# A change to a kernel

A Trainium2 kernel in raw Bass for eight cores. Each change is traced through the code before it is run; then its result is given, and at the end why.

## The inputs

The reference program's inputs, by name, type and shape, before any split over the cores:

~~~text
x: float32 [2, 2048, 512]
ctx_1024: float32 [2, 77, 512]
mask_SxS_ik1: int32 [2048, 2048]
mask_BxS2_ik0: int32 [2, 77]
L0_xattn_q_w: float32 [512, 512]
L0_xattn_q_b: float32 [512]
L0_xattn_k_w: float32 [512, 512]
L0_xattn_k_b: float32 [512]
L0_xattn_v_w: float32 [512, 512]
L0_xattn_v_b: float32 [512]
L0_xattn_o_w: float32 [512, 512]
L0_xattn_o_b: float32 [512]
L0_xattn_cq_w: float32 [512, 512]
L0_xattn_cq_b: float32 [512]
L0_xattn_ck_w: float32 [512, 512]
L0_xattn_ck_b: float32 [512]
L0_xattn_cv_w: float32 [512, 512]
L0_xattn_cv_b: float32 [512]
L0_xattn_co_w: float32 [512, 512]
L0_xattn_co_b: float32 [512]
L0_xattn_lin1_w: float32 [512, 2048]
L0_xattn_lin1_b: float32 [2048]
L0_xattn_lin2_w: float32 [2048, 512]
L0_xattn_lin2_b: float32 [512]
L0_xattn_ln1_g: float32 [512]
L0_xattn_ln1_b: float32 [512]
L0_xattn_ln2_g: float32 [512]
L0_xattn_ln2_b: float32 [512]
L0_xattn_ln3_g: float32 [512]
L0_xattn_ln3_b: float32 [512]
L1_xattn_Wq: float32 [512, 1024]
L1_xattn_bq: float32 [1024]
L1_xattn_Wk: float32 [512, 1024]
L1_xattn_bk: float32 [1024]
L1_xattn_Wv: float32 [512, 1024]
L1_xattn_bv: float32 [1024]
L1_xattn_Wo: float32 [1024, 512]
L1_xattn_bo: float32 [512]
L1_xattn_gamma: float32 [512]
L1_xattn_beta: float32 [512]
~~~

## The kernel

This version passes the check below. Parts that the changes do not touch are left out, as marked.

~~~python
from contextlib import ExitStack
import concourse.bass as bass
from concourse import mybir
F32 = mybir.dt.float32
F32R = mybir.dt.float32r
BF16 = mybir.dt.bfloat16
I32 = mybir.dt.int32
ALU = mybir.AluOpType
ACT = mybir.ActivationFunctionType
AX = mybir.AxisListType
CORES = 8
P = 128
B, S, D = 2, 2048, 512
SHARE = B * S // CORES
PER_BATCH = S // SHARE
T = SHARE // P
# ... lines 17 to 28 left out
EPS = 1e-5
# ... lines 30 to 46 left out
        self.at, self.fills, self.turn, self.last = {}, [0] * 8, 0, [None] * 8
# ... lines 48 to 83 left out
class Ring:
# ... lines 85 to 88 left out
    def add(self, name, src, is_split, done, pieces=None):
# ... lines 90 to 112 left out
    def load(self, sp, name):
        u = self.index[name]
        if u >= 2:
            _, s, done, _ = self.units[u - 2]
# ... lines 117 to 122 left out
    def round(self, eng, name, parts=range(KC), copy=False):
        u = self.index[name]
        s = self.units[u][1]
        if 0 in parts and s >= 2:
            eng.wait_ge(*[x for x in self.units if x[1] == s - 2][0][2])
        for c in parts:
# ... lines 129 to 134 left out
    def rest(self, eng, name, parts=range(KC)):
        u = self.index[name]
        s = self.units[u][1]
        for c in parts:
# ... lines 139 to 154 left out
class Core:
    def __init__(self, nc, ctx, a, out):
# ... lines 157 to 160 left out
        self.banks = Banks(psum, self.sem("bank_ready"), [self.sem(f"bank{b}_read") for b in range(8)])
    def sem(self, name):
        return self.ctx.enter_context(self.nc.semaphore(name))
# ... lines 164 to 170 left out
    def at(self, name, kb, shape, dt=F32):
# ... lines 172 to 237 left out
        for (what, part), lag in late:
            if i >= lag and (i - lag) % 4 == 0 and (i - lag) // 4 < T:
                yield what, ((i - lag) // 4, part)
class Setup:
    def __init__(self, k):
# ... lines 243 to 247 left out
        self.made = k.sem("constants_made")
        self.columns_in, self.context_in = k.sem("columns_in"), k.sem("context_in")
# ... lines 250 to 270 left out
class Choice:
    def __init__(self, k, setup):
# ... lines 273 to 279 left out
        self.mask_in = [k.sem(f"mask{b}_in") for b in range(NB)]
        self.row_in, self.first_in = k.sem("window_row_in"), k.sem("first_row_in")
        self.bias_made = k.sem("window_bias_made")
        self.seen, self.step = k.sem("mask_seen"), k.sem("choice_step")
# ... lines 284 to 309 left out
    def vector_decide(self, dve):
# ... lines 311 to 313 left out
        dve.scalar_tensor_tensor(self.bad[:, 1:2], self.bad[:, 0:1], 0.0, self.least[:, NB:NB + 1], ALU.is_equal,
                                 ALU.add).then_inc(self.step, 1)
        dve.wait_ge(self.step, 2)
        dve.scalar_tensor_tensor(self.bad[:, 0:1], self.least[:, NB + 1:NB + 2], 0.0, self.bad[:, 1:2],
                                 ALU.not_equal, ALU.add).then_inc(self.step, 1)
# ... lines 319 to 337 left out
class Projections:
    def __init__(self, k, setup, choice):
# ... lines 340 to 349 left out
        self.x_in = [k.sem(f"own_x{c}_in") for c in range(KC)]
        self.wx_in = k.sem("window_x_in")
        self.x_hi, self.x_split = k.sem("own_x_hi"), k.sem("own_x_split")
        self.wx_hi, self.wx_split = k.sem("window_x_hi"), k.sem("window_x_split")
        self.q_hi, self.k_hi = k.sem("q_hi"), k.sem("k_hi")
        self.v_row_in = k.sem("v_row_in")
        self.rows_one = k.sem("stack_rows_one")
        self.stacks_in = [k.sem(f"stacks{j}_in") for j in range(JH)]
# ... lines 358 to 369 left out
    def stack(self, sp, name, dst, parts, j):
        for part, h in enumerate(parts):
# ... lines 372 to 439 left out
    def vector_chunk(self, dve, name, hi_done, o):
# ... lines 441 to 444 left out
        dve.scalar_tensor_tensor(self.nat[name][1][:, o, :], k.banks.bank(f"{name}{o}")[:, 0:width],
                                 self.setup.columns[:, col:col + 1], self.nat[name][0][:, o, :].bitcast(F32),
                                 ALU.add, ALU.subtract).then_inc(k.banks.read_of(f"{name}{o}"), 1)
# ... lines 448 to 459 left out
    def vector_v(self, dve, t):
# ... lines 461 to 463 left out
        dve.tensor_tensor(self.v[:, t, :], k.banks.bank(f"v{t}"), self.v_row[:, :], ALU.add).then_inc(
            k.banks.read_of(f"v{t}"), 1)
class Context:
    def __init__(self, k, setup, name, heads, hd, k_units, v_units, kb, row_kb, raw_kb):
        self.k, self.setup, self.name, self.hd = k, setup, name, hd
        self.raw = {unit: k.at(f"{unit}_raw", kb8, [P, KC, BANK]) for unit, kb8 in raw_kb.items()}
        self.raw_in = {unit: k.sem(f"{unit}_raw_in") for unit in self.raw}
# ... lines 471 to 477 left out
        self.row_in = k.sem(f"{name}_v_row_in")
# ... lines 479 to 519 left out
    def vector_k(self, dve, units=None):
        banks = self.k.banks
        for u in units or range(len(self.k_units)):
# ... lines 523 to 525 left out
            dve.tensor_tensor(self.keys[:, u * KC:(u + 1) * KC, :],
                              banks.bank(name)[:, 0:KC * CTX].rearrange("p (o n) -> p o n", n=CTX),
                              self.setup.columns[:, col:col + KC].unsqueeze(2).to_broadcast([P, KC, CTX]),
                              ALU.add).then_inc(banks.read_of(name), 1)
    def vector_v(self, dve):
        banks = self.k.banks
        dve.wait_ge(self.row_in, 16)
        for u in range(len(self.v_units)):
            name = f"{self.name}_v{u}"
            dve.wait_ge(banks.ready, banks.made(name))
            dve.tensor_tensor(self.v[:, u * BANK:(u + 1) * BANK], banks.bank(name)[0:CTX, :],
                              self.row[:, u * BANK:(u + 1) * BANK], ALU.add).then_inc(banks.read_of(name), 1)
class Attention:
    SCALE = float(HD0) ** -0.5
    def __init__(self, k, setup, proj, choice, context):
        self.k, self.setup, self.proj, self.choice, self.context = k, setup, proj, choice, context
        self.weights = [k.at(f"weights{c}", 84 + 8 * c, [P, KC, SHARE]) for c in range(WT)]
        self.both = k.at("weights_added", 108, [P, KC, SHARE])
# ... lines 544 to 548 left out
        self.one = k.keep("inverse_sums", [P, T, KC])
        self.rows_in = [k.sem(f"most_rows{j}_in") for j in range(JH)]
        self.added, self.weighed = k.sem("weights_added"), k.sem("weighed")
        self.repeated = k.sem("inverse_repeated")
        self.hi_done, self.split = k.sem("att_hi"), k.sem("att_split")
        self.out = proj.nat["q"]
        banks = k.banks
        for what, n in attention_order():
# ... lines 557 to 582 left out
        for what, n in attention_order():
# ... lines 584 to 753 left out
    def gpsimd_add(self, pool, j, o):
# ... lines 755 to 758 left out
        pool.tensor_tensor(self.both[:, o, :], self.weights[0][:, o, :], self.weights[1][:, o, :],
                           ALU.add).then_inc(self.added, 1)
class AllKeys:
    SCALE = Attention.SCALE
    def __init__(self, k, setup, proj):
# ... lines 764 to 772 left out
        self.banks = Banks(k.banks.psum, k.sem("all_ready"), [k.sem(f"all_bank{b}_read") for b in range(8)])
# ... lines 774 to 777 left out
        for n in range(len(self.units)):
            self.banks.plan([f"s{n}_{b}" for b in range(NB)] + [f"t{n}_{b}" for b in range(NB)] + [f"o{n}"])
        self.w_in, self.x_in, self.row_in, self.mask_in = (k.sem(f"all_{n}_in") for n in ("w", "x", "v_row", "mask"))
        self.biased, self.lowest, self.exped, self.inverted, self.normed, self.hi_done = (
            k.sem(f"all_{n}") for n in ("mask_bias_made", "lowest", "exp_done", "inverted", "normed", "hi_done"))
# ... lines 783 to 798 left out
    def tensor(self, pe):
# ... lines 800 to 813 left out
        for n, (qt, o, j) in enumerate(self.units):
            rows = slice(j * HD0, (j + 1) * HD0)
            for b in range(NB):
                pe.matmul(banks.claim(pe, f"s{n}_{b}"), self.q[rows, o, qt * P:(qt + 1) * P],
                          self.keys[rows, o, b * KEYS:(b + 1) * KEYS], start=True, stop=True).then_inc(
                              banks.ready, 1)
            for b in range(NB):
                out = banks.claim(pe, f"t{n}_{b}")
                pe.wait_ge(self.normed, n + 1)
                for c in range(KT):
                    first = b * KEYS + c * P
                    last = pe.transpose(out[:, c * P:(c + 1) * P], self.weights[:, first:first + P], ident[:, :])
                last.then_inc(banks.ready, 1)
            out = banks.claim(pe, f"o{n}")
            for b in range(NB):
                pe.wait_ge(banks.read_of(f"t{n}_{b}"), banks.drained(f"t{n}_{b}"))
            h = o * JH + j
            for c in range(S // P):
                last = pe.matmul(out[o * HD0:(o + 1) * HD0, 0:P], self.v[:, c, h * HD0:(h + 1) * HD0],
                                 self.weights_t[:, c, :], start=c == 0, stop=c == S // P - 1)
            last.then_inc(banks.ready, 1)
    def wait_done(self, eng):
        last = f"o{len(self.units) - 1}"
        eng.wait_ge(self.banks.read_of(last), self.banks.drained(last))
    def scalar(self, act):
        banks = self.banks
        for n, (qt, o, j) in enumerate(self.units):
            act.wait_ge(self.lowest, n + 1)
            act.activation(self.weights[:, :], self.weights[:, :], ACT.Exp, bias=self.low[:, :], scale=-1.0,
                           accum_out=self.sum[:, :]).then_inc(self.exped, 1)
            rows = slice(o * HD0, (o + 1) * HD0)
            act.wait_ge(banks.ready, banks.made(f"o{n}"))
            act.activation(self.out[0][rows, j, qt * P:(qt + 1) * P], banks.bank(f"o{n}")[rows, 0:P],
                           ACT.Copy).then_inc(self.hi_done, 1)
    def vector(self, dve):
        banks = self.banks
        dve.wait_ge(self.row_in, 16)
        for n, (name, b) in enumerate(self.jobs):
            for i in range(4):
                src = banks.bank(f"p{n}{i}")
                dve.wait_ge(banks.ready, banks.made(f"p{n}{i}"))
                if name == "v":
                    ins = dve.tensor_tensor(self.v[:, b * KT + i, :], src, self.v_row[:, :], ALU.add)
                else:
                    dst = self.q[:, i, :] if name == "q" else self.keys[:, i, b * KEYS:(b + 1) * KEYS]
                    col = COLUMN[name] + i
                    ins = dve.tensor_scalar(dst, src, self.setup.columns[:, col:col + 1], None, ALU.add)
                ins.then_inc(banks.read_of(f"p{n}{i}"), 1)
        for n, (qt, o, j) in enumerate(self.units):
            if o == 0 and j == 0:
                dve.wait_ge(self.mask_in, 16 * (qt + 1))
                dve.tensor_scalar(self.bias[:, :], self.mask[:, :, :].rearrange("p b n -> p (b n)"), 0.0, -BIG,
                                  ALU.not_equal, ALU.mult).then_inc(self.biased, 1)
                dve.wait_ge(self.biased, qt + 1)
            for b in range(NB):
                dve.wait_ge(banks.ready, banks.made(f"s{n}_{b}"))
                cols = slice(b * KEYS, (b + 1) * KEYS)
                dve.tensor_tensor_reduce(self.weights[:, cols], banks.bank(f"s{n}_{b}"), self.bias[:, cols],
                                         -self.SCALE, 3.0e38, ALU.add, ALU.min, self.lows[:, b:b + 1]).then_inc(
                                             banks.read_of(f"s{n}_{b}"), 1)
            for b in range(NB):
                dve.wait_ge(banks.read_of(f"s{n}_{b}"), banks.drained(f"s{n}_{b}"))
            dve.tensor_reduce(self.low[:, :], self.lows[:, :], AX.X, ALU.min).then_inc(self.lowest, 1)
            dve.wait_ge(self.exped, n + 1)
            dve.reciprocal(self.inverse[:, :], self.sum[:, :]).then_inc(self.inverted, 1)
            dve.wait_ge(self.inverted, n + 1)
            dve.tensor_scalar(self.weights[:, :], self.weights[:, :], self.inverse[:, :], None, ALU.mult).then_inc(
                self.normed, 1)
            for b in range(NB):
                dve.wait_ge(banks.ready, banks.made(f"t{n}_{b}"))
                dve.tensor_copy(self.weights_t[:, b * KT:(b + 1) * KT, :], banks.bank(f"t{n}_{b}").rearrange(
                    "p (c q) -> p c q", q=P)).then_inc(banks.read_of(f"t{n}_{b}"), 1)
            rows, cols = slice(o * HD0, (o + 1) * HD0), slice(qt * P, (qt + 1) * P)
            dve.wait_ge(self.hi_done, n + 1)
            dve.tensor_tensor(self.out[1][rows, j, cols], banks.bank(f"o{n}")[rows, 0:P],
                              self.out[0][rows, j, cols].bitcast(F32), ALU.subtract).then_inc(
                                  banks.read_of(f"o{n}"), 1)
class Tail:
    def __init__(self, k, setup, name, stream, rows, xt):
        self.k, self.setup, self.name, self.x, self.rows, self.xt = k, setup, name, stream, rows, xt
        self.stats = k.stats
        self.mean_var, self.var_eps, self.rstd = k.mean_var, k.var_eps, k.rstd
# ... lines 896 to 903 stand in the diff
    def xn(self, t):
# ... lines 905 to 911 stand in the diff
            sp.dma_start(row[:, :], self.k.a[f"{self.name}_{src}"].partition_broadcast(P)).then_inc(self.rows_in, 16)
    def pool_bias(self, pool, t, before=None):
        pool.wait_ge(self.rows_in, 48)
        if before:
            pool.wait_ge(self.k.banks.ready, self.k.banks.made(before.xn(t)))
        pool.tensor_tensor(self.x[:, t, :], self.x[:, t, :], self.rows[0][:, :], ALU.add).then_inc(self.biased, 1)
    def vector(self, dve, t):
        self.vector_sum(dve, t)
        self.vector_norm(dve, t)
    def vector_sum(self, dve, t):
        banks, x = self.k.banks, self.x[:, t, :]
        dve.wait_ge(self.biased, t + 1)
        dve.wait_ge(banks.ready, banks.made(self.y(t)))
        dve.tensor_tensor(x, banks.bank(self.y(t)), x, ALU.add).then_inc(banks.read_of(self.y(t)), 1)
        dve.wait_ge(banks.read_of(self.y(t)), banks.drained(self.y(t)))
# ... lines 927 to 948 stand in the diff
        pe.wait_ge(self.normed, t + 1)
        for c in range(KC):
            last = pe.transpose(out[:, c * P:(c + 1) * P], self.x[:, t, c * P:(c + 1) * P], self.setup.ident[:, :])
        last.then_inc(banks.ready, 1)
    def scalar_turned(self, act, t):
        banks = self.k.banks
        act.wait_ge(banks.ready, banks.made(self.xn(t)))
        act.activation(self.xt[0][:, :, t * P:(t + 1) * P], banks.bank(self.xn(t)).rearrange("p (c q) -> p c q", q=P),
                       ACT.Copy).then_inc(self.hi_done, 1)
    def vector_turned(self, dve, t):
        banks = self.k.banks
        dve.wait_ge(self.hi_done, t + 1)
        dve.tensor_tensor(self.xt[1][:, :, t * P:(t + 1) * P], banks.bank(self.xn(t)).rearrange("p (c q) -> p c q", q=P),
                          self.xt[0][:, :, t * P:(t + 1) * P].bitcast(F32), ALU.subtract).then_inc(
                              banks.read_of(self.xn(t)), 1)
    def vector_all(self, dve):
        for what, t in (("norm", 0), ("norm", 1), ("turned", 0), ("norm", 2), ("turned", 1), ("norm", 3),
                        ("turned", 2), ("turned", 3)):
            if what == "norm":
                self.vector(dve, t)
            else:
                self.vector_turned(dve, t)
    def wait_turned(self, pe, tiles=range(T)):
        banks = self.k.banks
        for t in tiles:
            pe.wait_ge(banks.read_of(self.xn(t)), banks.drained(self.xn(t)))
# ... lines 975 to 981 stand in the diff
        name, w = self.tail.y(t), k.ring.of("o")
        out = k.banks.claim(pe, name) if 0 in chunks else k.banks.bank(name)
        for c in chunks:
            pe.wait_ge(self.att.split, c + 1)
            if t == 0:
                k.ring.wait_split(pe, "o", c)
            last = product(pe, out, [h[:, c, t * P:(t + 1) * P] for h in self.att.out],
                           [h[:, c, :] for h in w], c == 0, c == KC - 1)
        return last
# ... lines 991 to 997 stand in the diff
                begun = t < self.EARLY and not again
                self.part(pe, t, range(KC - 1 if begun else 0, KC)).then_inc(self.k.banks.ready, 1)
class Cross:
    def __init__(self, k, setup, name, heads, hd, context, before, tail, q_units, o_units, q_kb, at, kd_kb, sc_kb,
                 pt_kb, small_kb, mask_kb=None, amid=None, filler=None):
        self.k, self.setup, self.name, self.hd, self.context = k, setup, name, hd, context
        self.before, self.tail, self.q_units, self.o_units, self.masked = before, tail, q_units, o_units, mask_kb is not None
        self.ng, self.hg = heads * hd // P, P // hd
        self.gb = self.ng // 4
        self.filler = filler
        self.order = lambda ahead=0: cross_order(self.gb, amid, ahead)
        self.scale = float(hd) ** -0.5
        self.q = k.halves_at(f"{name}_q", q_kb, [P, self.ng, SHARE])
        self.att = at
        self.kd = k.halves_at(f"{name}_kd", kd_kb, [P, self.ng, self.hg * CTX])
        self.sc = [k.at(f"{name}_weights{s}", sc_kb + 4.9375 * s, [P, heads, CTX]) for s in range(2)]
        self.pt = [k.at(f"{name}_weights_t{s}", pt_kb + 8 * s, [CTX, heads, P]) for s in range(2)]
        self.top, self.neg, self.sums, self.inverse = (
            k.at(f"{name}_{n}", small_kb + i / 4, [P, T * heads])
            for i, n in enumerate(("max", "neg_max", "sums", "inverse")))
        self.zeroed, self.kd_hi, self.kd_split = (k.sem(f"{name}_kd_{n}") for n in ("zeroed", "hi", "split"))
        self.q_hi, self.maxed, self.negated, self.inverted, self.weighted, self.att_hi = (
            k.sem(f"{name}_{n}") for n in ("q_hi", "maxed", "negated", "inverted", "weighted", "att_hi"))
        if self.masked:
            self.one_row = k.at("one_row", mask_kb, [1, P], F32R)
            self.mask_i = k.at("context_mask", mask_kb + 0.5, [1, CTX], I32)
            self.mask_row = k.at("mask_row", mask_kb + 0.8125, [1, 4, CTX], F32R)
            self.mask_in, self.mask_made = k.sem("context_mask_in"), k.sem("mask_row_made")
    def plan(self):
        banks = self.k.banks
        for o in range(self.ng):
            if o == 2:
                banks.plan([self.before.xn(T - 1)])
            banks.plan([f"{self.name}_q{o}_0"])
        for what, n in self.order():
            if what == "score":
                banks.plan([f"{self.name}_s{n}"], (n % 3,))
            elif what == "turn":
                banks.plan([f"{self.name}_p{n}"], (3 + n % 2,))
            elif what == "query":
                banks.plan([f"{self.name}_q{n}_1"], (5 + n % 3,))
            elif what == "key":
                self.filler.plan_k((n,), (6 + n,))
            elif what == "weigh":
                banks.plan([f"{self.name}_o{n[0]}{n[1]}"], (5,))
            elif what == "out" and n[1] == 2 * self.gb - 1:
                banks.plan([self.tail.y(n[0])], (6 + n[0] % 2,))
            elif what == "flip" and self.filler:
                t = n[0]
                if t == T - 2:
                    self.filler.plan_v((0, 1), (3, 4))
                if t < T - 1:
                    banks.plan([self.tail.xn(t)], (t,))
    def gpsimd_zero(self, pool):
        for h in self.kd:
            pool.memset(h[:, :, :].bitcast(F32), 0.0).then_inc(self.zeroed, 1)
        if self.masked:
            pool.memset(self.one_row[:, :].bitcast(F32), 1.0).then_inc(self.zeroed, 1)
    def blocks(self, h):
        rows = slice(h * self.hd, (h + 1) * self.hd)
        return [d[rows, :, h * CTX:(h + 1) * CTX] for d in self.kd], self.context.keys[rows, :, :]
    def scalar_kd(self, act):
        banks = self.k.banks
        act.wait_ge(self.zeroed, 2)
        for u in range(len(self.context.k_units)):
            name = f"{self.context.name}_k{u}"
            act.wait_ge(banks.read_of(name), banks.drained(name))
# ... lines 1065 to 1073 stand in the diff
            pool.wait_ge(self.kd_split, h + 1)
    def vector_mask(self, dve):
        dve.wait_ge(self.mask_in, 16)
        for h in range(4):
            dve.tensor_scalar(self.mask_row[:, h, :], self.mask_i[:, :], 0.0, -BIG, ALU.is_equal,
                              ALU.mult).then_inc(self.mask_made, 1)
    def query(self, pe, o, half):
        k = self.k
        unit, oo = self.q_units[o // KC], o % KC
        w, cols = k.ring.of(unit), slice(half * SHARE // 2, (half + 1) * SHARE // 2)
        if o == 0:
            self.before.wait_turned(pe, range(half * T // 2, (half + 1) * T // 2))
        out = k.banks.claim(pe, f"{self.name}_q{o}_{half}")
        for c in range(KC):
            if oo == 0 and half == 0:
                k.ring.wait_split(pe, unit, c)
            last = product(pe, out[:, cols], [h[:, c, oo * P:(oo + 1) * P] for h in w],
                           [h[:, c, cols] for h in self.before.xt], c == 0, c == KC - 1)
        last.then_inc(k.banks.ready, 1)
    def tensor_q(self, pe):
        for o in range(self.ng):
            if o == 2:
                self.before.turn(pe, T - 1)
            self.query(pe, o, 0)
    def tensor(self, pe):
        k, banks, name = self.k, self.k.banks, self.name
        pe.wait_ge(self.kd_split, self.hg)
        if self.masked:
            pe.wait_ge(self.mask_made, 4)
            pe.wait_ge(self.zeroed, 3)
        for what, n in self.order():
            if what == "score":
                t, g = divmod(n, 4)
                out = banks.claim(pe, f"{name}_s{n}")
                if self.masked:
                    pe.matmul(out[:, 0:4 * CTX], self.one_row[:, :],
                              self.mask_row[:, :, :].rearrange("p h n -> p (h n)"), start=True, stop=False)
                for m in range(self.gb):
                    o = g * self.gb + m
                    if t % 2 == 0:
                        q = f"{name}_q{o}_{t // 2}"
                        pe.wait_ge(banks.read_of(q), banks.drained(q))
                    cols = slice(m * self.hg * CTX, (m + 1) * self.hg * CTX)
                    last = product(pe, out[:, cols], [h[:, o, t * P:(t + 1) * P] for h in self.q],
                                   [h[:, o, :] for h in self.kd], not self.masked, m == self.gb - 1)
                last.then_inc(banks.ready, 1)
            elif what == "turn":
                t, g = divmod(n, 4)
                out = banks.claim(pe, f"{name}_p{n}")
                pe.wait_ge(self.weighted, n + 1)
                for h in range(4):
                    last = pe.transpose(out[0:CTX, h * P:(h + 1) * P], self.sc[t % 2][:, g * 4 + h, :],
                                        self.setup.ident[:, :])
                last.then_inc(banks.ready, 1)
            elif what == "query":
                self.query(pe, n, 1)
            elif what == "key":
                self.filler.tensor_k(pe, (n,))
            elif what == "weigh":
                t, b = n
                if t == 0:
                    for u in range(len(self.context.v_units)):
                        v = f"{self.context.name}_v{u}"
                        pe.wait_ge(banks.read_of(v), banks.drained(v))
                for g in range(4):
                    pe.wait_ge(banks.read_of(f"{name}_p{4 * t + g}"), banks.drained(f"{name}_p{4 * t + g}"))
                out = banks.claim(pe, f"{name}_o{t}{b}")
                for o in range(4):
                    for h in range(self.hg):
                        head = (b * 4 + o) * self.hg + h
                        last = pe.matmul(out[h * self.hd:(h + 1) * self.hd, o * P:(o + 1) * P],
                                         self.context.v[:, head * self.hd:(head + 1) * self.hd],
                                         self.pt[t % 2][:, head, :], start=True, stop=True)
                last.then_inc(banks.ready, 1)
            elif what == "flip" and self.filler:
                if n[0] == T - 2:
                    self.filler.tensor_v(pe)
                if n[0] < T - 1:
                    self.tail.turn(pe, n[0])
            elif what == "out":
                t, piece = n
                out = banks.claim(pe, self.tail.y(t)) if piece == 0 else banks.bank(self.tail.y(t))
# ... lines 1156 to 1165 left out
    def scalar_q(self, act, o, half):
        banks, name = self.k.banks, f"{self.name}_q{o}_{half}"
        act.wait_ge(banks.ready, banks.made(name))
        col = COLUMN["cq" if self.name == "cross" else "q1"] + o
# ... lines 1170 to 1172 left out
    def vector_q(self, dve, o, half):
        banks, name = self.k.banks, f"{self.name}_q{o}_{half}"
        dve.wait_ge(self.q_hi, half * self.ng + o + 1)
        col = COLUMN["cq" if self.name == "cross" else "q1"] + o
        cols = slice(half * SHARE // 2, (half + 1) * SHARE // 2)
        dve.scalar_tensor_tensor(self.q[1][:, o, cols], banks.bank(name)[:, cols], self.setup.columns[:, col:col + 1],
                                 self.q[0][:, o, cols].bitcast(F32), ALU.add, ALU.subtract).then_inc(
                                     banks.read_of(name), 1)
    def scalar(self, act):
        banks, name = self.k.banks, self.name
        for what, n in self.order(SCALAR_AHEAD):
# ... lines 1184 to 1208 left out
            elif what == "flip" and self.filler:
                if n[0] < T - 1:
                    self.tail.scalar_turned(act, n[0])
    def vector(self, dve, between):
# ... lines 1213 to 1216 left out
        for what, n in self.order(VECTOR_AHEAD):
# ... lines 1218 to 1248 left out
            elif what == "sum":
                self.tail.vector_sum(dve, n[0])
            elif what == "norm":
                self.tail.vector_norm(dve, n[0])
            elif what == "flipped" and self.filler and n[0] < T - 2:
                self.tail.vector_turned(dve, n[0])
            between(what, n)
    def gpsimd(self, pool, between):
# ... lines 1257 to 1263 left out
        for what, n in self.order():
# ... lines 1265 to 1269 left out
            elif what == "norm":
                self.tail.pool_rstd(pool, n[0])
            between(what, n)
class Feed:
    RING = 3
    def __init__(self, k, setup, before, tail):
        self.k, self.setup, self.before, self.tail = k, setup, before, tail
        self.h = k.halves_at("hidden", 62, [P, NF, SHARE])
        self.raw = k.at("hidden_raw", 126, [P, self.RING, SHARE])
        self.hi_done, self.split, self.used = k.sem("hidden_hi"), k.sem("hidden_split"), k.sem("lin2_used")
        k.banks.plan([before.xn(T - 1)], (2,))
        k.banks.plan([f"h{o}" for o in range(NF)], (5, 6, 7, 0, 1, 2, 3, 4) * 2)
        tail.plan_ends()
# ... lines 1283 to 1302 left out
    def tensor_down(self, pe):
        k = self.k
        for f in range(4):
            w = k.ring.of(f"lin2_{f}")
            for t in range(T):
                out = k.banks.claim(pe, self.tail.y(t)) if f == 0 else k.banks.bank(self.tail.y(t))
# ... lines 1309 to 1314 left out
                if f == 3:
                    last.then_inc(k.banks.ready, 1)
                    if t > 0:
                        self.tail.turn(pe, t - 1)
# ... lines 1319 to 1338 left out
def build(nc, a, out):
    with ExitStack() as ctx:
# ... lines 1341 to 1344 left out
        k.ring = Ring(raw, halves, *([k.sem(f"unit_{n}{s}") for s in range(2)] for n in ("loaded", "hi", "split")))
        k.stats, k.mean_var, k.var_eps, k.rstd = (
            [k.keep(f"{n}{t}", [P, w]) for t in range(T)]
            for n, w in (("stats", 6), ("mean_var", 2), ("var_eps", 1), ("rstd", 1)))
# ... lines 1349 to 1351 left out
        rows0, rows1 = ([k.at(f"rows{s}_{n}", kb + 2 * i, [P, D]) for i, n in enumerate(("bias", "gain", "shift"))]
# ... lines 1353 to 1362 left out
        tail1 = Tail(k, setup, "ln1", k.stream, rows0, xt)
        join = Join(k, att, tail1)
        tail2 = Tail(k, setup, "ln2", k.stream, rows1, xt)
        cross = Cross(k, setup, "cross", H0, HD0, c0, tail1, tail2, ["cq"], ["co"], 62, att.out, 78, 88, 98, 114,
                      amid={1: (("key", 0),), 2: (("keyed", 0), ("key", 1)), 3: (("keyed", 1),),
                            **{4 + o: (("query", o),) for o in range(4)}}, filler=c1)
        cross.plan()
# ... lines 1370 to 1372 left out
        second = Cross(k, setup, "second", H1, HD1, c1, tail3, tail4, ["q1_0", "q1_1"], ["o1_0", "o1_1"], 62,
                       k.halves_at("second_att", 94, [P, 8, SHARE]), 132, 142, 0, 126, 43,
                       amid={o: (("query", o),) for o in range(8)})
        second.plan()
# ... lines 1377 to 1380 left out
        for name, split, done in (
                ("q", 1, until("q3")), ("k", 1, until("k3")), ("v", 1, until(f"v{WT - 1}")), ("o", 1, until(tail1.y(last_tile))), ("cq", 1, until("cross_q3_1")),
# ... lines 1383 to 1388 left out
            pieces = [k.sem(f"{name}_piece{c}_in") for c in range({"q": KC, "k": 2}[name])] if name in ("q", "k") else None
            k.ring.add(name, a["weights"][WEIGHT[name]], split, done, pieces)
        ring = k.ring
        stream_in = k.sem("stream_in")
        stored = k.sem("stored")
        def tensor_rest(pe, again):
            join.tensor(pe, again)
            cross.tensor_q(pe)
            cross.tensor(pe)
            feed.tensor_up(pe)
            feed.tensor_down(pe)
            second.tensor_q(pe)
            second.tensor(pe)
        def scalar_rest(act):
            cross.scalar_kd(act)
            for t in range(T):
                tail1.scalar_turned(act, t)
            for o in range(cross.ng):
                cross.scalar_q(act, o, 0)
            cross.scalar(act)
            tail2.scalar_turned(act, T - 1)
            ring.round(act, "lin1_1")
            for f in range(4):
                feed.scalar(act, f)
                if f == 2:
                    second.scalar_kd(act)
# ... lines 1415 to 1422 left out
            for o in range(second.ng):
                second.scalar_q(act, o, 0)
            second.scalar(act)
        def vector_rest(dve):
            tail1.vector_all(dve)
            for o in range(cross.ng):
                cross.vector_q(dve, o, 0)
# ... lines 1430 to 1434 left out
            cross.vector(dve, between)
# ... lines 1436 to 1438 left out
            second.vector_mask(dve)
# ... lines 1440 to 1442 left out
            for o in range(second.ng):
                second.vector_q(dve, o, 0)
# ... lines 1445 to 1447 left out
            second.vector(dve, between)
        with nc.Block() as block:
            @block.sync
            def _(sp):
# ... lines 1452 to 1489 left out
                tail1.sync_rows(sp)
# ... lines 1491 to 1507 left out
                sp.wait_ge(tail1.normed, T)
# ... lines 1509 to 1511 left out
                sp.dma_start(second.mask_i[:, :], a["context_mask"]).then_inc(second.mask_in, 16)
                for f in range(2, 4):
                    ring.load(sp, f"lin1_{f}")
                sp.wait_ge(tail2.normed, T)
# ... lines 1516 to 1520 left out
                for t in range(T):
                    sp.wait_ge(tail4.normed, t + 1)
# ... lines 1523 to 1525 left out
            def _(pe):
# ... lines 1527 to 1540 left out
            def _(act):
# ... lines 1542 to 1565 left out
                        att.scalar_hi(act, j - 2)
                att.scalar_hi(act, JH - 2)
                att.scalar_sums(act, JH - 1)
                att.scalar_av(act, JH - 1)
                att.scalar_hi(act, JH - 1)
                with act.If(choice.told(act, 0)):
                    scalar_rest(act)
                with act.Else():
                    act.wait_ge(att.split, JH + 1)
                    everywhere.scalar(act)
                    everywhere.wait_done(act)
                    scalar_rest(act)
            @block.vector
            def _(dve):
                for c in range(KC):
                    proj.vector_x(dve, c)
                    ring.rest(dve, "q", (c,))
                proj.vector_wx(dve)
                ring.rest(dve, "k")
                choice.vector_bias(dve)
                proj.vector_q(dve)
                ring.rest(dve, "v")
                proj.vector_k(dve)
                proj.vector_v(dve, 0)
                proj.vector_v(dve, 1)
                for n in range(EARLY):
                    att.vector_near(dve, n)
                    if n == 1:
                        proj.vector_v(dve, 2)
                    if n == 6:
                        c0.vector_k(dve)
                    if n == 10:
                        c0.vector_v(dve)
                for s in range(SLOTS):
                    j, r = divmod(s, WT * KC)
                    pair = EARLY + s // 3 * 2 + s % 3
                    if s % 3 < 2 and pair < PAIRS:
                        att.vector_near(dve, pair)
                    if j > 0:
                        if r == 8:
                            att.vector_invert(dve, j - 1)
                        if r == 11:
                            att.vector_divide(dve, j - 1)
                    if s == 28:
                        choice.vector_look(dve, NB - 1)
                        choice.vector_window(dve)
                    if s == 33:
                        choice.vector_differs(dve)
                    if s in (36, 37, 40):
                        choice.vector_look(dve, (36, 37, 40).index(s))
                    if s == 41:
                        choice.vector_decide(dve)
                choice.vector_other(dve)
                att.vector_invert(dve, JH - 1)
                att.vector_divide(dve, JH - 1)
                att.lo_last(dve)
                with dve.If(choice.told(dve, 0)):
                    vector_rest(dve)
                with dve.Else():
                    dve.wait_ge(att.split, JH + 1)
                    everywhere.vector(dve)
                    everywhere.wait_done(dve)
                    vector_rest(dve)
            @block.gpsimd
            def _(pool):
                setup.gpsimd(pool)
                for j in range(JH):
                    proj.gpsimd_rows(pool, j)
                for j in range(JH - 1):
                    for o in range(KC):
                        att.gpsimd_add(pool, j, o)
                    if j > 0:
                        att.lo(pool, j - 1)
                ring.rest(pool, "o")
                ring.rest(pool, "cq")
                att.lo(pool, JH - 2)
                pool.wait_ge(stream_in, 16)
                for t in range(T):
                    tail1.pool_bias(pool, t)
                with pool.If(choice.told(pool, 1)):
# ... lines 1646 to 1654 stand in the diff
                    if what == "score" and n == 2:
                        tail2.pool_bias(pool, T - 1, tail1)
                    if what == "score" and 5 <= n < 9:
                        ring.rest(pool, "co", (n - 5,))
                    if what == "score" and n >= 10 and n % 2 == 0:
                        ring.rest(pool, "lin1_0", ((n - 10) // 2,))
                cross.gpsimd(pool, between)
                ring.rest(pool, "lin1_0", (KC - 1,))
                ring.rest(pool, "lin1_1")
                def between(o):
                    if 1 <= o < 1 + T:
                        tail3.pool_bias(pool, o - 1, tail2)
# ... lines 1667 to 1673 stand in the diff
                ring.rest(pool, "q1_1")
                for t in range(T - 1):
                    tail4.pool_bias(pool, t, tail3)
                def between(what, n):
                    if what == "score" and n == 2:
                        tail4.pool_bias(pool, T - 1, tail3)
                    if what == "score" and 4 <= n < 12:
                        ring.rest(pool, f"o1_{n // 4 - 1}", (n % 4,))
                second.gpsimd(pool, between)
UNIT_NAMES = ["q", "k", "v", "o", "cq", "ck", "cv", "co"] + [f"{m}_{f}" for m in ("lin1", "lin2") for f in range(4)] \
    + [f"{m}1_{u}" for m in "qkvo" for u in range(2)]
WEIGHT = {name: n for n, name in enumerate(UNIT_NAMES)}
def kernel(**inputs):
    import numpy as np
    import concourse.bacc as bacc
    from concourse.bass_utils import run_bass_kernel_spmd
    first = {n[9:]: np.asarray(v) for n, v in inputs.items() if n.startswith("L0_xattn_")}
    second = {n[9:]: np.asarray(v) for n, v in inputs.items() if n.startswith("L1_xattn_")}
    def rows_first(w):
        return w.reshape(-1, P, w.shape[1]).transpose(1, 0, 2).reshape(P, -1)
    units = []
    for n in ("q", "k", "v"):
        units.append(rows_first(first[f"{n}_w"]))
    units.append(first["o_w"].reshape(KC, JH, HD0, D).transpose(0, 2, 1, 3).reshape(P, -1))
    for n in ("cq", "ck", "cv", "co"):
        units.append(rows_first(first[f"{n}_w"]))
    for f in range(4):
        units.append(rows_first(first["lin1_w"][:, f * BANK:(f + 1) * BANK]))
    for f in range(4):
        units.append(rows_first(first["lin2_w"][f * BANK:(f + 1) * BANK]))
    for n in ("Wq", "Wk", "Wv"):
        for u in range(2):
            units.append(rows_first(second[n][:, u * BANK:(u + 1) * BANK]))
    for u in range(2):
        units.append(rows_first(second["Wo"][u * BANK:(u + 1) * BANK]))
    shared = {"weights": np.ascontiguousarray(np.stack(units))}
    columns = [first["q_b"], first["k_b"], first["cq_b"], first["ck_b"], first["lin1_b"], second["bq"], second["bk"]]
    shared["columns"] = np.ascontiguousarray(np.concatenate([c.reshape(-1, P).T for c in columns], axis=1))
    shared.update(v_b=first["v_b"], cv_b=first["cv_b"], v1_b=second["bv"])
    for name, rows in (("ln1", (first["o_b"], first["ln1_g"], first["ln1_b"])),
                       ("ln2", (first["co_b"], first["ln2_g"], first["ln2_b"])),
                       ("ln3", (first["lin2_b"], first["ln3_g"], first["ln3_b"])),
                       ("ln4", (second["bo"], second["gamma"], second["beta"]))):
        for part, row in zip(("bias", "gain", "shift"), rows):
            shared[f"{name}_{part}"] = row
    x, context = np.asarray(inputs["x"]), np.asarray(inputs["ctx_1024"])
    mask, context_mask = np.asarray(inputs["mask_SxS_ik1"]), np.asarray(inputs["mask_BxS2_ik0"])
    in_maps = []
    for core in range(CORES):
        b, part = divmod(core, PER_BATCH)
        own = slice(part * SHARE, (part + 1) * SHARE)
        m = dict(shared)
        m["x"] = x[b, own]
        m["x_t"] = rows_first(x[b, own].T)
        m["x_blocks"] = np.concatenate([rows_first(x[b, n * KEYS:(n + 1) * KEYS].T) for n in range(NB)])
        m["mask_blocks"] = mask[own].reshape(T, P, NB, KEYS).transpose(2, 1, 0, 3).reshape(NB * P, T * KEYS)
        m["x_window"] = rows_first(x[b, OPEN:].T)
        m["mask_first"] = mask[own.start, OPEN:]
        m["context_t"] = rows_first(context[b].T)
        m["context_mask"] = context_mask[b:b + 1]
        in_maps.append({f"in_{n}": np.ascontiguousarray(v) for n, v in m.items()})
    nc = bacc.Bacc("TRN2", target_bir_lowering=False, num_devices=CORES)
    given = {n[3:]: nc.dram_tensor(n, v.shape, mybir.dt.from_np(v.dtype), kind="ExternalInput").ap()
             for n, v in in_maps[0].items()}
    out = nc.dram_tensor("out", (SHARE, D), F32, kind="ExternalOutput").ap()
    build(nc, given, out)
    result = run_bass_kernel_spmd(nc, in_maps, core_ids=list(range(CORES)))
    return np.concatenate([r["out"] for r in result.results]).reshape(B, S, D)
~~~

## The check

Each version is built for the chip and then run in the instruction-level simulator with its race detector on. The run must end, and the outputs must be finite and agree with the reference within bounds. A version can fail by a data race, a semaphore race, a deadlock, NaN or inf, wrong values, a read of memory that it has not written, or a refusal by the build. The simulator fills memory that was never written with NaN and refuses most reads of bytes that still belong to an earlier tile.

## Change 1, to the kernel above

~~~diff
--- before.py
+++ after.py
@@ -896,8 +896,8 @@
         self.rows_in = k.sem(f"{name}_rows_in")
         self.biased, self.stats_done, self.var_done = (
             k.sem(f"{name}_{n}") for n in ("residual_biased", "stats_done", "variance_done"))
-        self.rstd_steps, self.gained, self.normed = (
-            k.sem(f"{name}_{n}") for n in ("rstd_steps", "gained", "normed"))
+        self.rstd_done, self.gained, self.normed = (
+            k.sem(f"{name}_{n}") for n in ("rstd_done", "gained", "normed"))
         self.hi_done = k.sem(f"{name}_xt_hi")
     def y(self, t):
         return f"{self.name}_y{t}"
@@ -905,7 +905,7 @@
         return f"{self.name}_x{t}"
     ENDS = ("y", 0), ("y", 1), ("x", 0), ("y", 2), ("x", 1), ("y", 3), ("x", 2)
     def plan_ends(self, at=None):
-        for what, t in self.ENDS:
+        for what, t in at or self.ENDS:
             self.k.banks.plan([self.y(t) if what == "y" else self.xn(t)], at and [at[what, t]])
     def sync_rows(self, sp):
         for row, src in zip(self.rows, ("bias", "gain", "shift")):
@@ -927,22 +927,20 @@
         dve.bn_stats(self.stats[t][:, :], x).then_inc(self.stats_done, 1)
         dve.wait_ge(self.stats_done, t + 1)
         dve.bn_aggr(self.mean_var[t][:, :], self.stats[t][:, :]).then_inc(self.var_done, 1)
-        dve.wait_ge(self.var_done, t + 1)
+        dve.wait_ge(self.var_done, 2 * t + 1)
+        dve.tensor_scalar(self.var_eps[t][:, :], self.mean_var[t][:, 1:2], EPS, None, ALU.add).then_inc(self.var_done, 1)
         dve.scalar_tensor_tensor(x, x, self.mean_var[t][:, 0:1], self.rows[1][:, :], ALU.subtract,
                                  ALU.mult).then_inc(self.gained, 1)
     def vector_norm(self, dve, t):
         x = self.x[:, t, :]
         dve.wait_ge(self.gained, t + 1)
-        dve.wait_ge(self.rstd_steps, 2 * t + 2)
+        dve.wait_ge(self.rstd_done, t + 1)
         dve.scalar_tensor_tensor(x, x, self.rstd[t][:, :], self.rows[2][:, :], ALU.mult, ALU.add).then_inc(
             self.normed, 1)
     def pool_rstd(self, pool, t):
-        pool.wait_ge(self.var_done, t + 1)
-        pool.tensor_scalar(self.var_eps[t][:, :], self.mean_var[t][:, 1:2], EPS, None, ALU.add).then_inc(
-            self.rstd_steps, 1)
-        pool.wait_ge(self.rstd_steps, 2 * t + 1)
+        pool.wait_ge(self.var_done, 2 * t + 2)
         pool.tensor_tensor(self.rstd[t][:, :], self.var_eps[t][:, :], self.setup.half[:, :], ALU.pow).then_inc(
-            self.rstd_steps, 1)
+            self.rstd_done, 1)
     def turn(self, pe, t):
         banks = self.k.banks
         out = banks.claim(pe, self.xn(t))
@@ -975,7 +973,7 @@
 class Join:
     def __init__(self, k, att, tail):
         self.k, self.att, self.tail = k, att, tail
-        tail.plan_ends({("y", 0): 0, ("y", 1): 1, ("x", 0): 2, ("y", 2): 3, ("x", 1): 4, ("y", 3): 5, ("x", 2): 6})
+        tail.plan_ends({("y", 0): 0, ("y", 1): 1, ("y", 2): 3, ("y", 3): 5, ("x", 0): 2, ("x", 1): 4, ("x", 2): 6})
         k.banks.turn = 7
     def part(self, pe, t, chunks):
         k = self.k
@@ -991,7 +989,7 @@
     EARLY = 2
     def tensor(self, pe, again):
         pe.wait_ge(self.att.split, JH + 1)
-        for what, t in self.tail.ENDS:
+        for what, t in (*(("y", t) for t in range(T)), *(("x", t) for t in range(T - 1))):
             if what == "x":
                 self.tail.turn(pe, t)
             else:
@@ -1065,9 +1063,9 @@
         for h in range(self.hg):
             (hi, _), src = self.blocks(h)
             act.activation(hi, src, ACT.Copy).then_inc(self.kd_hi, 1)
-    def gpsimd_kd(self, pool):
+    def gpsimd_kd(self, pool, parts):
         pool.wait_ge(self.zeroed, 2)
-        for h in range(self.hg):
+        for h in parts:
             pool.wait_ge(self.kd_hi, h + 1)
             (hi, lo), src = self.blocks(h)
             pool.tensor_tensor(lo, src, hi.bitcast(F32), ALU.subtract).then_inc(self.kd_split, 1)
@@ -1646,9 +1644,11 @@
                     everywhere.wait_done(pool)
                 pool.wait_ge(att.split, JH + 1)
                 cross.gpsimd_zero(pool)
-                cross.gpsimd_kd(pool)
                 for t in range(T):
                     tail1.pool_rstd(pool, t)
+                    if 0 < t < 3:
+                        pool.wait_ge(tail1.rstd_done, t + 1)
+                        cross.gpsimd_kd(pool, (2 * t - 2, 2 * t - 1))
                 for t in range(T - 1):
                     tail2.pool_bias(pool, t, tail1)
                 def between(what, n):
@@ -1667,7 +1667,7 @@
                     if o == 6:
                         second.gpsimd_zero(pool)
                     if o == 12:
-                        second.gpsimd_kd(pool)
+                        second.gpsimd_kd(pool, range(second.hg))
                 feed.gpsimd(pool, between)
                 for t in range(T):
                     tail3.pool_rstd(pool, t)
~~~

### Trace

**Step 1. The hunks.**
- Tail init: `rstd_steps` becomes `rstd_done`; the semaphore count is unchanged.
- `plan_ends`: iterates `at or self.ENDS`, so plan order follows the dict when one is given.
- `vector_sum`, `vector_norm`, `pool_rstd`: the EPS add into `var_eps[t]` moves from Pool to DVE. `var_done` now counts two per tile and `rstd_done` one.
- Join init: y0..y3, then x0..x2, in banks 0, 1, 3, 5, 2, 4, 6.
- `Join.tensor`: all four `y`, then the turns of x0, x1, x2.
- `gpsimd_kd(pool, parts)`: partial loop over `h`.
- Pool body: cross kd is interleaved with `tail1.pool_rstd`; the second call uses `range(second.hg)`.

**Step 2. Counts of `var_done`.** DVE, tile 0: `bn_aggr` takes it to 1, the wait is `2 * t + 1` = 1, and the EPS add takes it to 2. Tile 1: 3, wait 3, then 4. Tile 3: 7, wait 7, then 8. Pool waits `2 * t + 2`: 2, 4, 6, 8.
Could `bn_aggr` of tile t+1 stand in for tile t's EPS add? Both increments come from DVE, which is a strict FIFO queue by the Trainium skill's TensorE page. The wait for 2t+3 on DVE also needs all earlier increments. Count 2t+2 is therefore the EPS add of tile t, even where the cross order might put sum t+1 before norm t. All increments of this semaphore are in `vector_sum`.

**Step 3. Reads behind the moved add.** The add reads `mean_var[t][:, 1:2]`, which `bn_aggr` on the same engine wrote. The Trainium skill's VectorE page warns that the DRAIN does not make a same-engine read-after-write safe. The wait at 2t+1 stands between them and also covers the `mean_var[t][:, 0:1]` pointer scalar of the next instruction. That instruction does not read `var_eps`. Pool's pow reads `var_eps[t]` after 2t+2, so the add has landed. The operands are SBUF fp32 [P, 1] with an immediate and are legal on DVE.

**Step 4. Reuse of the statistics between tails.** `k.stats`, `k.mean_var`, `k.var_eps` and `k.rstd` are shared by four tails. Can tail2's DVE add overwrite `var_eps[0]` while tail1's Pool pow reads it? DVE's `vector_norm` for tail1 waits `rstd_done >= t + 1`, and the pow increments that on completion. Tail2's sums follow `tail1.vector_all` in DVE order. Can tail2's pow overwrite `rstd[t]` while tail1's norm reads it? Pool waits for tail2's `var_done`. Before that, tail2's `biased` comes from Pool, whose bias waits for `before.xn(t)` to be made, and PE's turn waits `normed >= t + 1`. The old read of `rstd[t]` is finished.

**Step 5. `rstd_done`.** It rises 1, 2, 3, 4, by Pool alone, and norm t waits t+1. No printed user of `rstd_steps` remains.

**Step 6. Plan order against issue order.** One `ready` semaphore serves every bank, so `made(name)` must match the order of PE increments. Planned: y0, y1, y2, y3, x0, x1, x2. Issued by the tuple in `Join.tensor`: y0..y3 with `range(T)`, T = 512/128 = 4, then x0, x1, x2 with `range(T - 1)`. They match. The next increments are cross_q0_0, cross_q1_0, x3, as `plan` has at `o == 2`.
For tail3, `plan_ends()` gives `at` = None, iterates ENDS, and passes None as the banks. `tensor_down` at f = 3 issues y0, y1, x0, y2, x1, y3, x2, as ENDS says. Iterating a dict with tuple keys unpacks correctly, and `at[what, t]` finds each key.

**Step 7. Banks.** All seven are distinct, so each bank's own fill order is unchanged, and `k.banks.turn = 7` is set afterwards. The body of `Banks.plan` is left out; only its calls can be compared. The early parts of y0 and y1 remain in banks 0 and 1 and carry no increment until the last chunk.

**Step 8. Does issuing y2 and y3 before x0 close a cycle?** Y2 and y3 claim banks 3 and 5, whose earlier holders belong to attention, and need `att.split` and the "o" halves. None of that needs a turn. DVE runs norm 0 (y0), norm 1 (y1), then turned 0, which needs `hi_done` 1 from ACT, which needs x0. PE reaches x0 after y3 and waits `normed >= 1`, already supplied by norm 0. Then norm 2 needs y2, made long before. The last trip: turned 1 needs x1 (normed 2), norm 3 needs y3, turned 2 needs x2 (normed 3). PE then runs `tensor_q`, queries 0 and 1, then turn 3 with normed 4. Bank 0 for q1_0 needs y0 read, which happened in sum 0. No edge points back.

**Step 9. Pool's new interleave.** Is every kd part covered? `out[o * HD0:(o + 1) * HD0]` over KC = 4 blocks within 128 rows points to HD0 = 32, so `hg = P // hd` = 4. T=1 gives parts (0, 1), t=2 gives (2, 3); t=0 and t=3 give none. `kd_split` reaches 4, which PE's `pe.wait_ge(self.kd_split, self.hg)` needs. Inside the loop, `wait_ge(kd_hi, h + 1)` and the closing `pool.wait_ge(self.kd_split, h + 1)` keep absolute counts 1 to 4.

**Step 10. Cycles through Pool.** Rstd 1 needs var_done 4, after norm 0 and sum 1. Kd(0,1) needs kd_hi 2 from `scalar_kd`, which waits `zeroed` 2 (Pool, issued earlier) and c0's key banks, read during attention. Rstd 2 needs var_done 6, so DVE must pass turned 0, so ACT must be past `scalar_kd`; that needs nothing from Pool's kd. Kd(2,3) then needs kd_hi 4, already available. Rstd 3 needs sum 3, past turned 1. The waits on `rstd_done` 2 and 3 are met by the pow just before. The path after Else runs the same order.

**Step 11. Order lost by delaying kd.** Formerly every rstd came after all kd. Now the first rstds may finish before parts of kd. What could touch kd's inputs or outputs meanwhile? ACT writes xt for tiles 0 to 2, while kd and xt are both live into cross, so they cannot share bytes. `cross.q` is written only after ACT's `scalar_turned` of tile 3, which needs normed 4, so rstd 3, which Pool issues after waiting `kd_split` 4. The same chain covers SP's `wait_ge(tail1.normed, T)`. The c1 keys come within `cross.tensor`, behind `kd_split` 4. The addresses of xt and of c0's keys are left out, so an overlay of those two is not shown either way.

**Step 12. Second kd.** `range(second.hg)` runs exactly the former loop. The pass of `parts` has no other printed caller.

**Step 13. Weighing.** No count, bank or order is found broken. The riskiest new access is Pool's pow reading the DVE-written `var_eps[t]`, closed by `pool.wait_ge(self.var_done, 2 * t + 2)`. The remaining doubt is the unseen placement of c0's keys against xt. The forecast is that the version passes.

Verdict before the run: it passes the check (chance of passing: 87 in 100).

### Result

The version passed the check. It also gave the right result on a Trainium2 chip.

## Why change 1 passed

A near version failed with a data race:

~~~text
RaceCondition: Serialization hazard (Pool instruction with Q7 core 4 reading SBUF partitions 64-79 then Pool instruction with Q7 core 0 reading SBUF partitions 64-79): the earlier instruction is Pool instruction #51 and engine Pool is only synchronized with Pool instructions through #50 when the current instruction issues; two Q7 cores both reading, or both writing, the same 16 SBUF partitions at the same time can corrupt data and hang the Pool engine (seen on trn2 hardware). Make the Pool engine wait for the earlier instruction's completion before it issues the current one.
Earlier instruction:
[cut]
~~~

From that version to this one:

~~~diff
--- before.py
+++ after.py
@@ -1648,4 +1648,5 @@
                     tail1.pool_rstd(pool, t)
                     if 0 < t < 3:
+                        pool.wait_ge(tail1.rstd_done, t + 1)
                         cross.gpsimd_kd(pool, (2 * t - 2, 2 * t - 1))
                 for t in range(T - 1):
~~~

The weakest place is the new neighbour on Pool's queue: `cross.gpsimd_kd` now follows the pow of `pool_rstd`. In a Pool compute instruction the Q7 cores are counted from the operand's start partition. The pow starts at 0, so its core 4 reads partitions 64-79. With `hd` = 32, part 2 starts at row 64, so its core 0 reads 64-79. The Trainium skill's GPSIMD page says consecutive Pool instructions are not a barrier between cores; the wait on `kd_hi` is for ACT and proves nothing about the pow.

`pool.wait_ge(tail1.rstd_done, t + 1)` makes the pow complete first: at t = 2 it waits for 3, the third pow's increment. The near version lacks only that line, and its message names exactly core 4 then core 0 reading 64-79, with Pool synchronized only through #50 when #51 is the earlier instruction. The printed part of the message does not name the instructions, but the line that differs stands only before parts 0 and 2, and of these only part 2 starts at 64, so the pair is pow 2 and part 2. At t = 1, part 0 starts at 0 like the pow, so the maps agree. Parts 1 and 3 follow `pool.wait_ge(self.kd_split, h + 1)` of the part before. In the kernel before the change all of cross's kd parts, each with that wait, stood before the first rstd.

The trace in hindsight. The forecast was right, but the trace never tested the risk that the near version's run exposes. Step 10 met the deciding wait and only noted that `rstd_done` 2 and 3 "are met by the pow just before", checking it for cycles. Step 13 is false: "The riskiest new access is Pool's pow reading the DVE-written `var_eps[t]`"; it is kd part 2, whose core 0 reads partitions 64-79 right after the pow's core 4, held by the wait for `rstd_done` 3.

The counts, plan order and waits of steps 2 to 9 recount correctly. Steps 7 and 8 lean on the left-out body of `Banks` and the earlier bank holders. Step 11 left open an overlay of xt and c0's keys; the run reported no race there, and the chip's result was right.

To carry over. When Pool compute instructions are reordered or interleaved, compare the start partitions of each new pair of neighbours: where different Q7 cores would read the same 16 partitions, find the Pool wait on the earlier instruction's completion.
